# A change to a kernel

A Trainium2 kernel in Tile. Each change is traced through the code before it is run; then its result is given, and at the end why.

## The inputs

From the reference program:

~~~python
kernel_name = 'mk_gps_d1_gnn_r8_a1f707'
~~~

The reference program's inputs, by name, type and shape:

~~~text
x: float32 [1250, 512]
src: int32 [40000]
dst: int32 [40000]
edge_attr_20: float32 [40000, 20]
edge_attr_3: float32 [40000, 3]
edge_weight: float32 [40000]
L0_gnn_W_in2f_s: float32 [128, 128]
L0_gnn_W_in2f_v: float32 [128, 128]
L0_gnn_Wf1: float32 [20, 128]
L0_gnn_bf1: float32 [128]
L0_gnn_Wf2: float32 [128, 768]
L0_gnn_bf2: float32 [768]
L0_gnn_W1_s: float32 [256, 128]
L0_gnn_W1_v: float32 [256, 128]
L0_gnn_W2_s: float32 [128, 128]
L0_gnn_W2_v: float32 [128, 128]
L0_mix_Wq: float32 [512, 512]
L0_mix_bq: float32 [512]
L0_mix_Wk: float32 [512, 512]
L0_mix_bk: float32 [512]
L0_mix_Wv: float32 [512, 512]
L0_mix_bv: float32 [512]
L0_mix_Wo: float32 [512, 512]
L0_mix_bo: float32 [512]
L0_mix_gamma: float32 [512]
L0_mix_beta: float32 [512]
L0_ffn_router_w: float32 [8, 512]
L0_ffn_w_gate: float32 [8, 512, 1024]
L0_ffn_w_up: float32 [8, 512, 1024]
L0_ffn_w_down: float32 [8, 1024, 512]
~~~

## The kernel

This version passes the check below. Parts that the changes do not touch are left out, as marked.

~~~python
import math
from contextlib import ExitStack
import concourse.bass as bass
import concourse.tile as tile
from concourse import mybir
from concourse.masks import make_identity
from concourse.ap import dram_disjoint_views
from concourse._compat import with_exitstack
F32 = mybir.dt.float32
F32R = mybir.dt.float32r
BF16 = mybir.dt.bfloat16
F16 = mybir.dt.float16
I32 = mybir.dt.int32
AF = mybir.ActivationFunctionType
OP = mybir.AluOpType
AX = mybir.AxisListType
PSUM = bass.MemoryType.PSUM
DRAM = bass.MemoryType.DRAM
P = 128
N = 1250
D = 512
C = 128
E = 40000
NT = (N + P - 1) // P
NCH = (E + P - 1) // P
GC = 4
GL = 8
LE = GL * P
NG = (E + LE - 1) // LE
WN = 42
R1 = N + P
OV = 6 * P
RO = 3 * R1
RS = 39 * P
MW = 8 * 128 + 16
RBF = 20
NH = 8
NE = 8
HID = 1024
NB = 3
SB = NT
NS = NE * SB
LN_EPS = 1e-5
# ... lines 44 to 46 left out
BIG = 1.0e30
NPIECES = [(0, 512), (512, 1024), (1024, N)]
def rows(t):
    return min(P, N - t * P)
@with_exitstack
def gps_layer(ctx: ExitStack, tc: tile.TileContext, a, out):
    nc = tc.nc
    V, S, T, G = nc.vector, nc.scalar, nc.tensor, nc.gpsimd
    consts = ctx.enter_context(tc.tile_pool(name="consts", bufs=1))
    dram = ctx.enter_context(tc.tile_pool(name="dram", bufs=1, space=DRAM))
    def row_bcast(pool, name, width):
        t = pool.tile([P, width], F32, name=name + "_b")
        nc.sync.dma_start(t, bass.AP(tensor=a[name].tensor, offset=a[name].offset,
                                     ap=[[0, P], [1, width]]))
        return t
    x = consts.tile([P, NT, D], F32, name="x")
    S.preload_act_table_set("natural_log_exp_and_others")
    ident = consts.tile([P, P], F32, name="ident")
    make_identity(nc, ident)
    jp = consts.tile([P, P], I32, name="jp")
    G.iota(jp, pattern=[[1, P]], base=0, channel_multiplier=-1)
    lower = consts.tile([P, P], F32, name="lower")
    V.tensor_scalar(lower, jp, 0.0, None, op0=OP.is_lt)
    trash_i = consts.tile([P, 1], I32, name="trash_i")
    G.iota(trash_i, pattern=[[0, 1]], base=N, channel_multiplier=1)
    trash = consts.tile([P, 1], F32, name="trash")
    V.tensor_copy(trash, trash_i)
    place = consts.tile([P, 1], F32, name="place")
    V.tensor_scalar(place, trash, -float(N), None, op0=OP.add)
    one = consts.tile([P, 1], F32, name="one")
    V.memset(one, 1.0)
    trash1 = consts.tile([P, 1], F32, name="trash1")
    V.tensor_scalar(trash1, trash, 1.0, None, op0=OP.add)
    num_i = consts.tile([P, P], I32, name="num_i")
    G.iota(num_i, pattern=[[1, P]], base=0, channel_multiplier=0)
    num = consts.tile([P, P], F32, name="num")
    V.tensor_copy(num, num_i)
    before = consts.tile([P, P], BF16, name="before")
    V.tensor_scalar(before, jp, 0.0, None, op0=OP.is_gt)
    ones_b = consts.tile([P, P], BF16, name="ones_b")
    V.memset(ones_b, 1.0)
    first_i = consts.tile([P, NE], I32, name="first_i")
    G.iota(first_i, pattern=[[SB * P, NE]], base=0, channel_multiplier=0)
    first_slot = consts.tile([P, NE], F32, name="first_slot")
    V.tensor_copy(first_slot, first_i)
    e_i = consts.tile([P, NE], I32, name="e_i")
    G.iota(e_i, pattern=[[-1, NE]], base=NE, channel_multiplier=0)
    e_rank = consts.tile([P, NE], F32, name="e_rank")
    V.tensor_copy(e_rank, e_i)
    zd = dram.tile([N, D], F32, name="zd")
    table = dram.tile([N, D], F32, name="table")
    tab3 = dram.tile([3, N, D], BF16, name="tab3")
    sums = dram.tile([RS, MW], F32, name="sums")
    sum_views = dram_disjoint_views(sums, 3)
    f_hi = dram.tile([RBF, NCH * P], F32, name="f_hi")
    f_lo = dram.tile([RBF, NCH * P], F32, name="f_lo")
    rel_d = dram.tile([NG, LE], BF16, name="rel_d")
    to_d = dram.tile([P, NCH], F16, name="to_d")
    yb_d = dram.tile([9, NCH * P], BF16, name="yb_d")
    def rsqrt(pool, r, v, width, n=P):
        y = pool.tile([P, width], F32, name="rs_y")
        S.activation(y[:n], v, AF.Ln)
        S.activation(y[:n], y[:n], AF.Exp, scale=-0.5)
        h = pool.tile([P, width], F32, name="rs_h")
        V.tensor_mul(h[:n], y[:n], y[:n])
        V.tensor_mul(h[:n], h[:n], v)
        V.tensor_scalar(h[:n], h[:n], -0.5, 1.5, op0=OP.mult, op1=OP.add)
        V.tensor_mul(r, y[:n], h[:n])
    def norm_stats(pool, src):
        mv = pool.tile([P, NT, 2], F32, name="mv")
        V.memset(mv, 1.0)
        for t in range(NT):
            n = rows(t)
            st = pool.tile([P, 6], F32, name="bnst", bufs=3)
            V.bn_stats(st[:n], src[:n, t, :])
            V.bn_aggr(mv[:n, t, :], st[:n])
        ve = pool.tile([P, NT], F32, name="ve")
        V.tensor_scalar(ve, mv[:, :, 1], LN_EPS, None, op0=OP.add)
        r = pool.tile([P, NT], F32, name="rstd")
        rsqrt(pool, r, ve, NT)
        return mv, r
    def normed(dst, src, mv, r, t):
        n = rows(t)
        V.tensor_scalar(dst, src, mv[:n, t, 0:1], r[:n, t:t + 1],
                        op0=OP.subtract, op1=OP.mult)
    def softplus_shifted(pool, dst, src, n, w, bias=None, scale=1.0):
        b = 0.0 if bias is None else bias
        u = pool.tile([P, w], F32, name="sp_u")
# ... lines 135 to 137 left out
        r = pool.tile([P, w], F32, name="sp_r")
# ... lines 139 to 145 left out
    epool = ep.enter_context(tc.tile_pool(name="epool", bufs=1))
    ry0 = epool.tile([P, NCH], F32, name="ry0")
    yc = epool.tile([P, NCH, 3], F32, name="yc")
    to_f = epool.tile([P, NCH], F32, name="to_f")
    row_i = epool.tile([P, NCH], I32, name="row_i")
    jb_i = epool.tile([1, NG], I32, name="jb_i")
    bad_i = epool.tile([1, 1], I32, name="bad_i")
    p2s = ExitStack()
    k2 = {}
    def edge_constants():
        p2 = p2s.enter_context(tc.tile_pool(name="p2", bufs=1, side="right"))
        k2['w1r'] = w1r = p2.tile([96, C], F32, name="w1r")
# ... lines 158 to 165 left out
        k2['w1s'] = w1s = p2.tile([96, C], F32R, name="w1s")
# ... lines 167 to 169 left out
        for k in range(3):
            st = p2.tile([96, LE], F32R, name=f"st{k}")
# ... lines 172 to 174 left out
        k2['w2r'] = w2r = p2.tile([P, 4 * C], F32, name="w2r")
# ... lines 176 to 178 left out
        k2['w2s'] = w2s = p2.tile([P, 2, 4 * C], F32R, name="w2s")
# ... lines 180 to 182 left out
        k2['b2r'] = b2r = p2.tile([64, 4 * C], F32, name="b2r")
# ... lines 184 to 188 left out
        k2['b2s'] = b2s = p2.tile([64, 4 * C], F32R, name="b2s")
        V.tensor_copy(b2s, b2r)
        V.tensor_sub(b2s[32:64], b2r[32:64], b2s[32:64].bitcast(F32))
        k2['half'] = half = p2.tile([P, 1], F32, name="half")
        V.memset(half, 0.5)
        wn_i = p2.tile([P, 1], I32, name="wn_i")
        k2['win_no'] = win_no = p2.tile([P, 1], F32, name="win_no")
# ... lines 196 to 199 left out
        sel_f = p2.tile([9, 3, WN], F32, name="sel_f")
        k2['sel'] = sel = p2.tile([9, 3, WN], BF16, name="sel")
# ... lines 202 to 206 left out
    ones_r = epool.tile([P, P], F32R, name="ones_r")
    PASSES = ((1, 0), (0, 1), (0, 0))
    with tc.tile_pool(name="p1", bufs=1) as p1, \
            tc.tile_pool(name="p1w", bufs=2) as p1w, \
            tc.tile_pool(name="ptw", bufs=2) as ptw, \
            tc.tile_pool(name="ps1", bufs=3, space=PSUM) as ps1, \
            tc.tile_pool(name="ps1k", bufs=2, space=PSUM) as ps1k, \
            tc.tile_pool(name="ps1c", bufs=1, space=PSUM) as ps1c, \
            ExitStack() as top, ExitStack() as kvx, \
            tc.manual_schedule():
        tc.keep_in_program_order(S.preload_act_table_set("natural_log_exp_and_others"))
        ps1kv = kvx.enter_context(tc.tile_pool(name="ps1kv", bufs=1, space=PSUM))
        gamma_b, beta_b = (p1.tile([P, D], F32, name=k + "_b") for k in ("gamma", "beta"))
        kvo = p1.tile([P, 2, 4, D], F32R, name="kvo")
        ksum = p1.tile([P, 4, 2], F32, name="ksum")
        bias_r = p1.tile([P, 2, D], F32R, name="bias_r")
        w_in = p1.tile([P, 2, 2, C], F32R, name="w_in")
        wk, wv = (p1.tile([P, 2, 4, D], F32R, name=k) for k in ("wk", "wv"))
        kv = p1.tile([P, 4, P], F32, name="kv")
        nil = p1.tile([1, 2 * (P + 2)], F32R, name="nil")
        vts = [p1.tile([P, 4, P + 2], F32, name=f"vt{k}") for k in range(2)]
        pkv = [ps1kv.tile([P, 2, P + 2], F32, name=f"pkv{k}") for k in range(2)]
        bad = p1.tile([P, 2], F32, name="bad")
        ZW = MW // 8
        zero = p1.tile([P, ZW], F32, name="zero")
        def zero_sums(k):
            nc.sync.dma_start(
                sums[k * P:(k + 1) * P, :].rearrange("p (j c) -> p j c", j=8),
                zero[:, None, :].to_broadcast([P, 8, ZW]))
        def start():
            to_i = p1.tile([P, 2, NCH], I32, name="to_i")
            nc.sync.dma_start(to_i[:, 1], a["to_n"])
            nc.sync.dma_start(to_i[:, 0], a["to_pc"])
            to_h = p1.tile([P, NCH], F16, name="to_h")
# ... lines 241 to 249 left out
            for k in range(2):
                T.matmul(pkv[k].rearrange("p j c -> p (j c)"), nil[:, :P], nil,
                         start=True, stop=False)
        def product(ps, n, lhs, rhs, b):
            h = slice(64 * (b // 2), 64 * (b // 2) + 64)
            T.matmul(ps[:n], ones_r[h, :n], bias_r[h, b % 2, :], start=True, stop=False)
            k = 0
            for l, r_ in PASSES:
                for j in range(4):
                    k += 1
                    T.matmul(ps[:n], lhs[:, l, j, :n], rhs[:, r_, j, :], start=False, stop=(k == 12))
        def blocks(k):
            if k == "Wo":
                return [a[k][j * P:(j + 1) * P, :] for j in range(4)]
            v = a[k][C:D, :].rearrange("(c i) f -> i c f", i=3)
            return [a[k][0:C, :]] + [v[i] for i in range(3)]
        def split_weights(parts, eng):
            raws = {}
            todo = [(dst, j, src) for dst, k in parts for j, src in enumerate(blocks(k))]
            for i in range(0, len(todo) + 2, 2):
                for k in (i, i + 1):
                    if k < len(todo):
                        raws[k] = p1w.tile([P, D], F32, name="w_raw", bufs=4)
# ... lines 273 to 280 left out
        def by_two(steps):
            for _ in steps:
                next(steps, None)
                yield
        def small_weights():
            w_raw = p1w.tile([P, 2, C], F32, name="w_in_raw", bufs=1)
            nc.sync.dma_start(w_raw[:, 0, :], a["W_in2f_s"])
            nc.sync.dma_start(w_raw[:, 1, :], a["W_in2f_v"])
            pb = top.enter_context(tc.tile_pool(name="pb", bufs=1, side="right"))
            b_raw = pb.tile([P, 2, D], F32, name="b_raw")
            G.memset(b_raw, 0.0)
            for b, k in enumerate(("bk", "bv", "bq", "bo")):
                for o in (0, 32):
                    o += 64 * (b // 2)
                    nc.sync.dma_start(b_raw[o:o + 1, b % 2, :],
                                      a[k].rearrange("(o d) -> o d", o=1))
            ones = pb.tile([P, P], F32, name="ones")
            V.memset(ones, 1.0)
            V.tensor_copy(ones_r, ones)
            yield
            yield
            S.copy(w_in[:, 0], w_raw)
            G.tensor_sub(w_in[:, 1], w_raw, w_in[:, 0].bitcast(F32))
            G.tensor_copy(bias_r, b_raw)
            for o in (32, 96):
                G.tensor_sub(bias_r[o:o + 32], b_raw[o:o + 32], bias_r[o:o + 32].bitcast(F32))
            top.close()
            yield
            for w, k in ((gamma_b, "gamma"), (beta_b, "beta")):
                nc.sync.dma_start(w, bass.AP(tensor=a[k].tensor, offset=a[k].offset,
                                             ap=[[0, P], [1, D]]))
            yield
            yield from by_two(directions())
            yield from features()
        def norm_steps(src, dst, n, k):
            bn = p1w.tile([P, 6], F32, name=k + "bn")
            mv1 = p1w.tile([P, 2], F32, name=k + "mv")
            V.bn_stats(bn[:n], src)
            V.bn_aggr(mv1[:n], bn[:n])
            ve, r1, y, h = (p1w.tile([P, 1], F32, name=k + v) for v in ("ve", "r1", "y", "h"))
            V.tensor_scalar(ve[:n], mv1[:n, 1:2], LN_EPS, None, op0=OP.add)
            S.activation(y[:n], ve[:n], AF.Ln)
            S.activation(y[:n], y[:n], AF.Exp, scale=-0.5)
            yield
            V.tensor_mul(h[:n], y[:n], y[:n])
            V.tensor_mul(h[:n], h[:n], ve[:n])
            V.tensor_scalar(h[:n], h[:n], -0.5, 1.5, op0=OP.mult, op1=OP.add)
            V.tensor_mul(r1[:n], y[:n], h[:n])
            V.tensor_scalar(dst, src, mv1[:n, 0:1], r1[:n], op0=OP.subtract, op1=OP.mult)
            yield
        def load_x(t):
            xin = p1w.tile([P, D], F32, name="xin", bufs=3)
            nc.sync.dma_start(xin[:rows(t)], a["x"][t * P:t * P + rows(t), :])
            return xin
        def by_feature(t, got):
            n = rows(t)
            zT = p1w.tile([P, 2, 4, P], F32R, name="zT", bufs=4)
            ps = ps1.tile([P, 4, P], F32, name="ps")
# ... lines 339 to 346 left out
            yield
            got.append(zT)
        def elu1(dst, ps, n):
            e = p1w.tile([P, D], F32, name="elu_e")
            S.activation(e[:n], ps[:n], AF.Exp)
            yield
            V.tensor_scalar(e[:n], e[:n], 1.0, None, op0=OP.min)
            V.scalar_tensor_tensor(dst, ps[:n], 0.0, e[:n], op0=OP.max, op1=OP.add)
            yield
        def node(t):
# ... lines 357 to 359 left out
            yield
            yield from norm_steps(xin[:n], x[:n, t, :], n, "x")
            got = []
            yield from by_feature(t, got)
            zT, = got
            pk = ps1k.tile([P, D], F32, name="pk")
            product(pk, n, zT, wk, 0)
            yield
            pv = ps1k.tile([P, D], F32, name="pk")
            product(pv, n, zT, wv, 1)
            kb = p1w.tile([P, D], F32, name="kb", bufs=4)
            yield from elu1(kb[:n], pk, n)
            vt = vts[t % 2]
            S.copy(vt[:n, :, :P], pv[:n].rearrange("p (j c) -> p j c", j=4))
            pt = ps1.tile([P, 4, C], F32, name="ps")
# ... lines 375 to 382 left out
            tb = p1w.tile([P, D], F32, name="tb")
# ... lines 384 to 387 left out
            for l in range(3):
                t3 = p1w.tile([P, D], BF16, name="t3", bufs=3)
# ... lines 390 to 395 left out
        def values_out():
# ... lines 397 to 403 left out
            for j in range(2):
                ws.append(p1w.tile([P, D], F32, name="w_raw", bufs=4))
                nc.sync.dma_start(ws[j], blocks("Wo")[j])
            yield
            pkt = ps1.tile([P, 4, P], F32, name="ps")
# ... lines 409 to 411 left out
            kvt = p1.tile([P, 4, P], F32, name="kvt")
            S.copy(kvt, pkt)
            yield
            for j in range(4):
                po = ps1.tile([P, D], F32, name="ps")
# ... lines 417 to 419 left out
                if j < 2:
                    ws.append(p1w.tile([P, D], F32, name="w_raw", bufs=4))
# ... lines 422 to 425 left out
        def queries(t):
# ... lines 427 to 430 left out
            pq = ps1k.tile([P, D], F32, name="pk")
            product(pq, n, zT, wq, 2)
            yield
            qf = p1w.tile([P, D], F32, name="kb", bufs=4)
# ... lines 435 to 438 left out
            def transposed():
                pt = psq.tile([P, 4, P], F32, name="pt")
                for j in range(4):
                    T.transpose(pt[:, j, :n], qf[:n, j * P:(j + 1) * P], ident[:n, :n])
                return pt
            pt = transposed()
            yield
            qT = p1w.tile([P, 4, P], F32, name="qT")
            S.copy(qT[:, :, :n], pt[:, :, :n])
            yield
            pden = ps1.tile([P, NH], F32, name="ps")
# ... lines 450 to 453 left out
            den = p1w.tile([P, NH], F32, name="den")
# ... lines 455 to 461 left out
            qT = p1w.tile([P, 2, 4, P], F32R, name="zT", bufs=4)
# ... lines 463 to 467 left out
            po = ps1k.tile([P, D], F32, name="pk")
            product(po, n, qT, kvo, 3)
            yield
            y = p1w.tile([P, D], F32, name="tb")
# ... lines 472 to 479 left out
        pos = p1.tile([P, 2], F16, name="pos")
        cnt = p1.tile([P, NCH, 4], F32, name="cnt")
        CB = P // 2
        pcs = ps1c.tile([P, 2, CB, 4], F32, name="pcs")
        QC = 10
        ids_of, eqs = {}, {}
        def counted(k):
            for j0, j1, lo, hi in ((0, 2, 0, NCH), (2, 3, 0, NCH - 1), (3, 4, 2, NCH)):
                u0, u1 = max(lo, k * CB), min(hi, (k + 1) * CB)
                S.copy(cnt[:, u0:u1, j0:j1], pcs[:, k % 2, u0 - k * CB:u1 - k * CB, j0:j1])
        def load_ids(q):
            lo, hi = max(q - 1, 0), min(q + QC + 2, NCH)
            ids = ptw.tile([P, (QC + 3) * P], F16, name="ids", bufs=3)
            nc.sync.dma_start(ids[:, :(hi - lo) * P],
                              bass.AP(tensor=to_d.tensor, offset=to_d.offset + lo * P,
                                      ap=[[0, P], [1, (hi - lo) * P]]))
            ids_of[q] = ids
        def compare(d):
            q = d // QC * QC
            lo = max(q - 1, 0)
            a0, a1 = max(d - 1, 0), min(d + 3, NCH)
            eq = ptw.tile([P, 4, P], F16, name="eq", bufs=2 * EQ)
            V.tensor_scalar(eq[:, :a1 - a0, :].rearrange("p c e -> p (c e)"),
                            ids_of[q][:, (a0 - lo) * P:(a1 - lo) * P],
                            to_f[:, d:d + 1], None, op0=OP.is_equal)
            eqs[d] = eq
            if d % QC == QC - 1 and d + 1 + 2 * QC < NCH:
                load_ids(d + 1 + 2 * QC)
        def count(d):
            eq, a0 = eqs.pop(d), max(d - 1, 0)
            for c, k in ((d, 0), (d - 1, 2), (d + 2, 3)):
                if 0 <= c < NCH:
                    w = 2 if k == 0 else 1
                    T.matmul(pcs[:, c // CB % 2, c % CB, k:k + w], eq[:, c - a0, :], pos[:, :w],
                             start=True, stop=True)
            if d % CB == 1 and d > CB:
                counted(d // CB - 1)
# ... lines 517 to 541 left out
        def targets():
            pt_ = top.enter_context(tc.tile_pool(name="pt", bufs=1, side="right"))
            own_i = pt_.tile([P, 2, NCH], I32, name="own_i")
            nc.sync.dma_start(own_i, bass.AP(tensor=a["base"].tensor, offset=a["base"].offset,
                                             ap=[[0, P], [1, 2 * NCH]]))
            two = pt_.tile([P, NCH], F32, name="two")
            V.tensor_scalar(two, cnt[:, :, 1], -0.5, place, op0=OP.mult, op1=OP.add)
            V.tensor_scalar(two, two, 0.0, None, op0=OP.is_gt)
            near = pt_.tile([P, NCH], F32, name="near")
# ... lines 551 to 557 left out
            many = pt_.tile([P, NCH], BF16, name="many")
            V.scalar_tensor_tensor(many, cnt[:, :, 0], 2.5, near, op0=OP.is_gt, op1=OP.add)
            pm = ps1.tile([P, NCH], F32, name="ps")
            T.matmul(pm, before, many, start=True, stop=True)
            pt = ps1.tile([P, NCH], F32, name="ps")
            T.matmul(pt, ones_b, many, start=True, stop=True)
            yield
            run = [pt_.tile([P, NCH], F32, name=f"run{k}") for k in range(2)]
            V.tensor_copy(run[0], pt)
            k, d = 0, 1
            while d < NCH:
                V.tensor_copy(run[1 - k][:, :d], run[k][:, :d])
                V.tensor_add(run[1 - k][:, d:], run[k][:, d:], run[k][:, :NCH - d])
                k, d = 1 - k, 2 * d
                yield
            slot = pt_.tile([P, NCH], F32, name="slot")
# ... lines 574 to 576 left out
            mx = pt_.tile([P, 1], F32, name="mx")
            V.tensor_scalar(mx, run[k][:, NCH - 1:], OV + 0.5, None, op0=OP.is_gt)
            bsum = pt_.tile([P, 1], F32, name="bsum")
            V.tensor_add(bsum, bad[:, 0:1], bad[:, 1:2])
            V.tensor_add(bsum, bsum, mx)
            bb = pt_.tile([P, 1], BF16, name="bb")
            V.tensor_copy(bb, bsum)
            pb = ps1.tile([P, 1], F32, name="ps")
            T.matmul(pb, ones_b, bb, start=True, stop=True)
            yield
            V.tensor_copy(bad_i, pb[0:1, :])
            own = pt_.tile([P, NCH], F32, name="own")
            base = pt_.tile([P, 2, NCH], F32, name="base")
# ... lines 590 to 606 left out
            yield
            top.close()
            yield from edge_constants()
        def directions():
            pd = top.enter_context(tc.tile_pool(name="pd", bufs=1, side="right"))
            wt = pd.tile([P, NCH], F32, name="wt")
# ... lines 613 to 618 left out
            for k in ("r_pc", "r_n"):
                r3 = pd.tile([P, NCH, 3], F32, name="r3")
                yb = pd.tile([P, 3, NCH], F32, name="yb")
# ... lines 622 to 628 left out
                ss = pd.tile([P, NCH], F32, name="ss")
                V.tensor_reduce(ss, sq, AX.X, OP.add)
                yield
                ir = pd.tile([P, NCH], F32, name="ir")
                rsqrt(pd, ir, ss, NCH)
                yield
                irb = ir[:, :, None].to_broadcast([P, NCH, 3])
                if k == "r_pc":
                    V.scalar_tensor_tensor(yc, r3, Y1 / Y0, irb, op0=OP.mult, op1=OP.mult)
                    yield
                    yield
                    continue
                V.scalar_tensor_tensor(yb.rearrange("p i c -> p c i"), r3,
                                       Y1 / Y0 / math.sqrt(3.0), irb, op0=OP.mult, op1=OP.mult)
                yield
                for l in range(3):
                    y3 = pd.tile([P, 3, NCH], BF16, name="y3", bufs=2)
# ... lines 646 to 651 left out
                    yield
            top.close()
            pd = top.enter_context(tc.tile_pool(name="pd", bufs=1, side="right"))
            fg_i = pd.tile([NG, LE], I32, name="fg_i")
# ... lines 656 to 659 left out
            fg = pd.tile([NG, LE], F32, name="fg")
            V.tensor_copy(fg, fg_i)
            yield
            jb = pd.tile([NG, 1], F32, name="jb")
# ... lines 664 to 667 left out
            rel = pd.tile([NG, LE], BF16, name="rel")
# ... lines 669 to 682 left out
            jb_r = p1.tile([1, NG], I32, name="jb_r")
            nc.sync.dma_start(jb_r, a["from_g"][:, 0:1].rearrange("g o -> o g"))
            yield
            jb_f = p1.tile([1, NG], F32, name="jb_f")
# ... lines 687 to 691 left out
            yield
            top.close()
        FP = 10
        FW = RBF * NCH // FP
        flat = [d.rearrange("k e -> (k e)").rearrange("(p w) -> p w", p=P)
                for d in (a["fT"], f_hi[:, :], f_lo[:, :])]
        def features():
            pfp = top.enter_context(tc.tile_pool(name="pf", bufs=3, side="right"))
            fs = {}
            for q in range(FP + 2):
                if q < FP:
                    fs[q] = [pfp.tile([P, FW], F32 if k == "fr" else F32R, name=k)
                             for k in ("fr", "fh", "fl")]
                    nc.sync.dma_start(fs[q][0], flat[0][:, q * FW:(q + 1) * FW])
                if 1 <= q <= FP:
                    fr, fh, fl = fs[q - 1]
                    S.copy(fh, fr)
                    G.tensor_sub(fl, fr, fh.bitcast(F32))
                if q >= 2:
                    cols = slice((q - 2) * FW, (q - 1) * FW)
                    nc.sync.dma_start(flat[1][:, cols], fs[q - 2][1].bitcast(F32))
                    nc.sync.dma_start(flat[2][:, cols], fs[q - 2][2].bitcast(F32))
                yield
            top.close()
            ready.append(True)
        EQ, ZF, ZS = 6, 1, 50
        R0 = 1
        jobs = []
        start()
        attending, ready = [], []
        def advance():
            done = [j for j in jobs if next(j, j) is j]
            for j in done:
                jobs.remove(j)
        zeros = iter(range(RS // P))
        at_round = [0]
        def rounds(k):
            for _ in range(k):
                advance()
                at_round[0] += 1
                if at_round[0] > ZF and (at_round[0] % 2 == 0 or at_round[0] > ZS):
                    z = next(zeros, None)
                    if z is not None:
                        zero_sums(z)
        jobs += [node(0), small_weights(), split_weights([(wk, "Wk"), (wv, "Wv")], V)]
        rounds(3)
        jobs += [node(1)]
        rounds(3)
        jobs.append(same_targets())
        for t in range(2, NT):
            jobs.insert(t, node(t))
            rounds(3)
        rounds(6)
        wq = p1.tile([P, 2, 4, D], F32R, name="wk")
        jobs.append(split_weights([(wq, "Wq")], G))
        rounds(6)
        jobs.append(values_out())
        rounds(2)
        with tc.tile_pool(name="psq", bufs=2, space=PSUM) as psq:
            for t in range(NT):
                jobs.append(queries(t))
                rounds(3)
                if t == 2:
                    attending.append(True)
            while jobs:
                rounds(1)
            for z in zeros:
# ... lines 759 to 761 left out
    with p2s, tc.tile_pool(name="ps2", bufs=2, space=PSUM) as ps2:
        p2x = ExitStack()
        p2w = p2x.enter_context(tc.tile_pool(name="p2w", bufs=2))
# ... lines 765 to 767 left out
        def load_group(g):
# ... lines 769 to 773 left out
            rb = p2w.tile([W3, LE], BF16, name="rb", bufs=3)
            nc.sync.dma_start(rb[:, :w], bass.AP(tensor=rel_d.tensor, offset=rel_d.offset + lo,
                                                 ap=[[0, W3], [1, w]]))
            yr = p2w.tile([9, LE], BF16, name="yr", bufs=3)
            nc.sync.dma_start(yr[:, :w], yb_d[:, lo:lo + w])
            j = nc.values_load(jb_i[0:1, g:g + 1], engines=[mybir.EngineType.SP],
                               min_val=0, max_val=N - WN,
                               skip_runtime_bounds_check_because="it is clamped to that above")
            t3 = p2w.tile([W3, D], BF16, name="t3", bufs=3)
            tv = p2w.tile([W3, C], F32, name="tv", bufs=3)
# ... lines 784 to 788 left out
        def hots_start(g):
            _, rb, _, _, _ = groups[g]
            w = min(LE, NCH * P - g * LE)
            ha = p2w.tile([W3, LE], BF16, name="ha")
            V.tensor_scalar(ha[:, :w], rb[:, :w], win_no[:W3], None, op0=OP.is_equal)
            hb = p2w.tile([W3, LE], F32, name="hb")
            hots[g] = (ha, hb)
        def half_w(hg):
            return min(GC * P, NCH * P - hg * GC * P)
        def hots_y(hg):
            g, o = hg // 2, (hg % 2) * GC * P
            w = half_w(hg)
            ha, hb = hots[g]
            yr = groups[g][2]
            py = ps2.tile([P, GC * P], F32, name="ph", bufs=1)
            T.matmul(py[:W3, :w], sel.rearrange("k i n -> k (i n)"), yr[:, o:o + w],
                     start=True, stop=True)
            pyb[hg] = py
        def hots_b(hg):
            g, o = hg // 2, (hg % 2) * GC * P
            w = half_w(hg)
            ha, hb = hots[g]
            V.tensor_mul(hb[:, o:o + w], ha[:, o:o + w], pyb.pop(hg)[:W3, :w])
        def hidden_units(hg):
            st, o = groups[hg // 2][0], (hg % 2) * GC * P
            w = half_w(hg)
            ph = ps2.tile([P, GC * P], F32, name="ph", bufs=1)
            T.matmul(ph[:, :w], w1s, st[:, o:o + w], start=True, stop=True)
            u = p2w.tile([P, GC * P], F32, name="u")
            S.activation(u[:, :w], ph[:, :w], AF.Abs)
            yield
            h = p2w.tile([P, GC * P], F32, name="h")
            V.tensor_scalar(h[:, :w], ph[:, :w], 0.0, None, op0=OP.max)
            S.activation(u[:, :w], u[:, :w], AF.Exp, scale=-1.0)
            yield
            S.activation(u[:, :w], u[:, :w], AF.Ln, bias=half, scale=0.5)
            yield
            G.tensor_add(h[:, :w], h[:, :w], u[:, :w])
            yield
            yield
            hs = p2w.tile([P, 2, GC * P], F32R, name="hs", bufs=4)
            S.copy(hs[:, 0, :w], h[:, :w])
            yield
            V.tensor_sub(hs[:, 1, :w], h[:, :w], hs[:, 0, :w].bitcast(F32))
            hidden[hg] = hs
        def products(c):
            hg, k = divmod(c, GC)
            g = hg // 2
            cols = slice(k * P, (k + 1) * P)
            eo = slice((c % GL) * P, (c % GL + 1) * P)
            pw = ps2.tile([P, 4, C], F32, name="pw")
            hs = hidden[hg]
            pwf = pw.rearrange("p j f -> p (j f)")
            T.matmul(pwf, ones_r[0:64], b2s, start=True, stop=False)
            for x_, y_ in ((1, 0), (0, 1), (0, 0)):
                T.matmul(pwf, hs[:, x_, cols], w2s[:, y_], start=False, stop=(x_ + y_ == 0))
            filt[c] = pw
            pg = ps2.tile([P, 4, C], F32, name="pg")
            _, _, _, t3, tv = groups[g]
            ha, hb = hots[g]
            T.matmul(pg.rearrange("p j f -> p (j f)"), ha[:, eo], t3, start=True, stop=True)
            took[c] = pg
        def dots(hg, k):
            c = hg * GC + k
            if c >= NCH:
                return
            if k == 0:
                dotp[hg] = ps2.tile([P, GC, C], F32, name="pd")
            eo = slice((c % GL) * P, (c % GL + 1) * P)
            T.matmul(dotp[hg][:, k, :], hots[hg // 2][1][:, eo], groups[hg // 2][4],
                     start=True, stop=True)
        scaled, whole = {}, {}
        def scale(c):
            w = p2w.tile([P, 4, C], F32, name="w", bufs=3)
            S.activation(w, filt.pop(c), AF.Copy, scale=ry0[:, c:c + 1])
            scaled[c] = w
        def messages(c):
            w, pg, pd = scaled.pop(c), took.pop(c), dotp[c // GC]
            m = p2w.tile([P, 9 * C + 16], F32, name="m", bufs=5)
            mb = m[:, :9 * C].rearrange("p (j f) -> p j f", j=9)
            G.tensor_copy(m[:, 9 * C:], to_f[:, c:c + 1].to_broadcast([P, 16]))
            V.tensor_mul(mb[:, 0:2, :], pg[:, 0:1, :].to_broadcast([P, 2, C]), w[:, 0:2, :])
            V.tensor_mul(mb[:, 6:9, :], pg[:, 1:4, :], w[:, 3:4, :].to_broadcast([P, 3, C]))
            V.tensor_mul(mb[:, 2, :], pd[:, c % GC, :], w[:, 2, :])
            V.tensor_scalar(mb[:, 3, :], mb[:, 0, :], yc[:, c, 0:1], None, op0=OP.mult)
            whole[c] = m
        def added(c):
            m = whole.pop(c)
            mb = m[:, :9 * C].rearrange("p (j f) -> p j f", j=9)
            for i in (1, 2):
                S.activation(mb[:, 3 + i, :], mb[:, 0, :], AF.Copy, scale=yc[:, c, i:i + 1])
            G.indirect_dma_start(
                out=sum_views[c % 3][:, :],
                out_offset=bass.IndirectOffsetOnAxis(ap=row_i[:, c:c + 1], axis=0),
                in_=m[:, C:], in_offset=None, compute_op=OP.add)
        NHG = (NCH + GC - 1) // GC
        with tc.manual_schedule():
# ... lines 886 to 893 left out
            for hg in range(3):
                for _ in hidden_units(hg):
                    pass
# ... lines 897 to 901 left out
            for c in range(NCH):
# ... lines 903 to 912 left out
                if k == 0 and hg + 3 < NHG:
                    running.append(hidden_units(hg + 3))
                running = [r for r in running if next(r, r) is not r]
                if k == 0 and hg % 2 == 0 and hg // 2 + 1 < NG:
                    hots_start(hg // 2 + 1)
# ... lines 918 to 921 left out
            added(NCH - 1)
        p2x.close()
        pl = p2x.enter_context(tc.tile_pool(name="pl", bufs=2))
        def add_first(o, idc, k, dst):
            px = ps2.tile([P, P], F32, name="ph", bufs=1)
            idb = pl.tile([P, P], F32, name="idb")
            V.tensor_copy(idb, idc.to_broadcast([P, P]))
            T.transpose(px, idb, ident)
            same = pl.tile([P, P], F32, name="same")
            V.tensor_scalar(same, px, idc, None, op0=OP.is_equal)
            scr = pl.tile([P, P], F32, name="scr")
            cn = pl.tile([P, 1], F32, name="cn")
            V.scalar_tensor_tensor(scr, px, idc, lower, op0=OP.is_equal, op1=OP.mult, accum_out=cn)
            off = pl.tile([P, 1], F32, name="off")
            V.tensor_sub(off, trash, idc)
            V.scalar_tensor_tensor(off, cn, 0.5, off, op0=OP.is_gt, op1=OP.mult)
            ri = pl.tile([P, 1], I32, name="ri")
            V.scalar_tensor_tensor(ri, off, float(k * R1), idc, op0=OP.add, op1=OP.add)
            acc = pl.tile([P, MW], F32, name="acc")
            V.memset(acc[:, 8 * C:], 0.0)
            for hf in range(2):
                pa = ps2.tile([P, 4 * C], F32, name="pw")
                T.matmul(pa, same, o[:, hf * 512:(hf + 1) * 512], start=True, stop=True)
                S.copy(acc[:, hf * 512:(hf + 1) * 512], pa)
            G.indirect_dma_start(out=dst[:, :],
                                 out_offset=bass.IndirectOffsetOnAxis(ap=ri[:, 0:1], axis=0),
                                 in_=acc, in_offset=None, compute_op=OP.add)
        with tc.manual_schedule():
            late = []
            for b in range(OV // P):
                o = pl.tile([P, MW], F32, name="o", bufs=OV // P)
                nc.sync.dma_start(o, sums[RO + b * P:RO + (b + 1) * P, :])
                late.append(o)
            for b, o in enumerate(late):
                idc = pl.tile([P, 1], F32, name="idc")
# ... lines 957 to 959 left out
        with tc.If(bad_v > 0):
            zs = pl.tile([P, MW], F32, name="zs")
            V.memset(zs, 0.0)
            nc.sync.dma_start(sums[:, :].rearrange("(t p) c -> p t c", p=P),
                              zs[:, None, :].to_broadcast([P, RS // P, MW]))
            fr = pl.tile([RBF + 1, P], F32, name="fr_s")
            V.memset(fr, 1.0)
            one_r = pl.tile([1, P], F32, name="one_s")
            V.memset(one_r, 1.0)
            with tc.For_i(0, NCH, 1) as c:
                nc.sync.dma_start(fr[:RBF, :], a["fT"][:, bass.ds(c * P, P)])
                fi = pl.tile([P, 1], I32, name="fi_s")
                nc.sync.dma_start(fi, a["from_g"].rearrange("g e -> (g e)")[bass.ds(c * P, P)]
                                  .rearrange("(p o) -> p o", o=1))
                yk, rk, tk = (pl.tile([P, w], F32, name=f"{k}_s")
# ... lines 975 to 978 left out
                ph = ps2.tile([P, P], F32, name="ph", bufs=1)
                T.matmul(ph, w1r[:RBF + 1, :], fr, start=True, stop=True)
                u, h = (pl.tile([P, P], F32, name=f"{k}_s") for k in ("u", "h"))
# ... lines 982 to 985 left out
                pw = ps2.tile([P, 4, C], F32, name="pw")
                T.matmul(pw.rearrange("p j f -> p (j f)"), h, w2r, start=True, stop=False)
                T.matmul(pw.rearrange("p j f -> p (j f)"), one_r, b2r[0:1], start=False, stop=True)
                w = pl.tile([P, 4, C], F32, name="w_s")
                S.activation(w, pw, AF.Copy, scale=rk)
                g = pl.tile([P, 4, C], F32, name="g_s")
# ... lines 992 to 994 left out
                m = pl.tile([P, 9, C], F32, name="m_s")
                dot = pl.tile([P, C], F32, name="dot_s")
# ... lines 997 to 1009 left out
    with tc.tile_pool(name="p3", bufs=1) as p3, \
            tc.tile_pool(name="p3w", bufs=2) as p3w, \
            tc.tile_pool(name="ps3", bufs=8, space=PSUM) as ps3:
        w1 = p3.tile([P, 2, 2, C], F32, name="w1")
        nc.sync.dma_start(w1[:, 0], a["W1_s"].rearrange("(f k) c -> f k c", k=2))
        nc.sync.dma_start(w1[:, 1], a["W1_v"].rearrange("(f k) c -> f k c", k=2))
        w2 = p3.tile([P, 2, C], F32, name="w2")
# ... lines 1017 to 1019 left out
        for t in range(NT):
            n = rows(t)
            ld = [p3w.tile([P, 8, C], F32, name=f"s{k}") for k in range(3)]
# ... lines 1023 to 1028 left out
            sT = p3w.tile([P, 8, P], F32, name="sT")
            for hf in range(2):
                pt = ps3.tile([P, 4, P], F32, name="ps")
# ... lines 1032 to 1034 left out
            p1t = ps3.tile([P, 4, P], F32, name="ps")
# ... lines 1036 to 1040 left out
            h = p3w.tile([P, 4, P], F32, name="h")
            softplus_shifted(p3w, h[:, 0, :n], p1t[:, 0, :n], n, P, scale=i1)()
            V.tensor_scalar(h[:, 1:4, :n], p1t[:, 1:4, :n], i1, None, op0=OP.mult)
            po = ps3.tile([P, 4, C], F32, name="ps")
# ... lines 1045 to 1050 left out
    with tc.tile_pool(name="p4", bufs=1) as p4, \
            tc.tile_pool(name="p4w", bufs=2) as p4w, \
            tc.tile_pool(name="ps4", bufs=8, space=PSUM) as ps4:
        spare = p4.tile([P, D], F32, name="spare")
        V.memset(spare, 0.0)
        nc.sync.dma_start(out[N:N + P, :], spare)
        rw = p4.tile([P, 4, NE], F32, name="rw")
        nc.sync.dma_start(rw, a["rwT"].rearrange("(j p) e -> p j e", p=P))
        lg = p4.tile([P, NT, NE], F32, name="lg")
        V.memset(lg, 0.0)
        mv, r = norm_stats(p4w, x)
        for t in range(NT):
            n = rows(t)
            z = p4w.tile([P, D], F32, name="z")
# ... lines 1065 to 1067 left out
            pt = ps4.tile([P, 4, P], F32, name="ps")
            for j in range(4):
                T.transpose(pt[:, j, :n], z[:n, j * P:(j + 1) * P], ident[:n, :n])
            zT = p4w.tile([P, 4, P], F32, name="zT")
            S.copy(zT[:, :, :n], pt[:, :, :n])
            pl = ps4.tile([P, NE], F32, name="ps")
# ... lines 1074 to 1079 left out
        dmy_i = p4.tile([P, NT], I32, name="dmy_i")
        G.iota(dmy_i, pattern=[[P, NT]], base=1, channel_multiplier=1)
        tok = p4.tile([P, NT], F32, name="tok")
        V.tensor_copy(tok, dmy_i)
        valid = p4.tile([P, NT], F32, name="valid")
        V.tensor_scalar(valid, tok, float(N), None, op0=OP.is_le)
        oh = p4.tile([P, 2, NT, NE], F32, name="oh")
        def best(l, k):
            top = p4.tile([P, NT], F32, name=f"top{k}")
            V.tensor_reduce(top, l, AX.X, OP.max)
            eq = p4.tile(shape, F32, name=f"eq{k}")
            V.tensor_tensor(eq, l, top[:, :, None].to_broadcast(shape), OP.is_equal)
            V.tensor_mul(eq, eq, rank)
            first = p4.tile([P, NT], F32, name=f"first{k}")
            V.tensor_reduce(first, eq, AX.X, OP.max)
            V.tensor_tensor(oh[:, k], rank, first[:, :, None].to_broadcast(shape), OP.is_equal)
            return top
        top1 = best(lg, 0)
        lg2 = p4.tile(shape, F32, name="lg2")
        V.scalar_tensor_tensor(lg2, oh[:, 0], -BIG, lg, op0=OP.mult, op1=OP.add)
        top2 = best(lg2, 1)
        gate = p4.tile([P, 2, NT], F32, name="gate")
# ... lines 1102 to 1108 left out
        mb = p4.tile([P, NT + 1, NE], BF16, name="mb")
        V.memset(mb, 0.0)
        V.tensor_add(mb[:, :NT], oh[:, 0], oh[:, 1])
        pos = ps4.tile([P, NT + 1, NE], F32, name="ps")
        T.matmul(pos, before, mb, start=True, stop=False)
# ... lines 1114 to 1117 left out
        slots = p4.tile(shape, F32, name="slots")
        V.tensor_add(slots, pos[:, :NT], first_slot[:, None, :].to_broadcast(shape))
        cnt = p4.tile([1, NE], F32, name="cnt")
        V.tensor_copy(cnt, pos[0:1, NT, :])
        V.tensor_mul(oh, oh, slots[:, None].to_broadcast([P, 2, NT, NE]))
        slot = p4.tile([P, 2, NT], F32, name="slot")
        V.tensor_reduce(slot, oh, AX.X, OP.add)
        si = p4.tile([P, 2, NT], I32, name="si")
        V.tensor_copy(si, slot)
        ri = p4.tile([P, 2, NT], I32, name="ri")
        V.tensor_scalar(ri, si, P - 1, None, op0=OP.bitwise_and)
        V.tensor_scalar(si, si, 7, None, op0=OP.arith_shift_right)
        row = p4.tile([P, 2, NT], F32, name="row")
        blk = p4.tile([P, 2, NT], F32, name="blk")
        V.tensor_copy(row, ri)
        V.tensor_copy(blk, si)
        idv = p4.tile([P, NT], F32, name="idv")
        V.tensor_mul(idv, tok, valid)
        with tc.tile_pool(name="p4t", bufs=1) as p4t:
            at_row = p4t.tile([P, 2 * NT, P], F32, name="at_row")
            at_blk = p4t.tile([P, 2, NT, NS], F32, name="at_blk")
            id_blk = p4t.tile([P, 2 * NT, NS], F32, name="id_blk")
# ... lines 1140 to 1151 left out
            pid = ps4.tile([P, NS], F32, name="ps")
            for i in range(2 * NT):
                T.matmul(pid, at_row[:, i, :], id_blk[:, i, :], start=(i == 0), stop=(i == 2 * NT - 1))
            pwt = ps4.tile([P, NS], F32, name="ps")
# ... lines 1156 to 1158 left out
        wts = p4.tile([P, NS], F32, name="wts")
        V.tensor_copy(wts, pwt)
        ids = p4.tile([P, NS], F32, name="ids")
        V.tensor_copy(ids, pid)
        idg = p4.tile([P, NS], I32, name="idg")
        V.tensor_scalar(idg, ids, -1.0, 0.0, op0=OP.add, op1=OP.max)
        off = p4.tile([P, NS], F32, name="off")
        V.tensor_scalar(off, ids, 0.0, trash1, op0=OP.is_equal, op1=OP.mult)
        ida = p4.tile([P, NS], I32, name="ida")
        V.scalar_tensor_tensor(ida, ids, -1.0, off, op0=OP.add, op1=OP.add)
        def gather_rows(dst, idx):
            G.indirect_dma_start(out=dst, out_offset=None, in_=zd[:, :],
                                 in_offset=bass.IndirectOffsetOnAxis(ap=idx, axis=0))
        def add_rows(src, idx):
            G.indirect_dma_start(out=out, out_offset=bass.IndirectOffsetOnAxis(ap=idx, axis=0),
                                 in_=src, in_offset=None, compute_op=OP.add)
        with tc.tile_pool(name="p5w", bufs=10) as p5w, \
                tc.tile_pool(name="p5r", bufs=3) as p5r, \
                tc.tile_pool(name="p5", bufs=1) as p5, \
                tc.tile_pool(name="p5x", bufs=2) as p5x:
            def piece(src):
                raw = p5r.tile([P, src.shape[1] * src.shape[2]], F32, name="raw")
                nc.sync.dma_start(raw.rearrange("p (j f) -> p j f", j=src.shape[1]), src)
                hl = p5w.tile([P, 2, raw.shape[1]], F32R, name="hl")
                S.copy(hl[:, 0], raw)
                V.tensor_sub(hl[:, 1], raw, hl[:, 0].bitcast(F32))
                return hl.rearrange("p h (j f) -> p h j f", j=src.shape[1])
            PASSES = ((1, 0), (0, 1), (0, 0))
            CAP = NB * P
            for e in range(NE):
                xT = p5x.tile([P, 2, 4, CAP], F32R, name="xT")
                for b in range(NB):
                    s = e * SB + b
                    xg = p4w.tile([P, D], F32, name="xg", bufs=4)
                    gather_rows(xg, idg[:, s:s + 1])
                    pt = ps4.tile([P, 4, P], F32, name="ps")
# ... lines 1195 to 1199 left out
                act = p5.tile([P, 2, 8, CAP], F32R, name="act")
                for c in range(4):
# ... lines 1202 to 1204 left out
                    for h in range(2):
                        q = 2 * c + h
                        hs = slice(h * P, (h + 1) * P)
                        pg, pu = (ps4.tile([P, 512], F32, name="ps") for _ in range(2))
# ... lines 1209 to 1215 left out
                        sl = p4w.tile([P, CAP], F32, name="sl")
# ... lines 1217 to 1222 left out
                for b in range(NB):
                    s = e * SB + b
                    cols = slice(b * P, (b + 1) * P)
                    py = ps4.tile([P, D], F32, name="ps")
# ... lines 1227 to 1232 left out
                    y = p4w.tile([P, D], F32, name="y", bufs=3)
                    S.activation(y, py, AF.Copy, scale=wts[:, s:s + 1])
                    add_rows(y, ida[:, s:s + 1])
        nbf = p4.tile([1, NE], F32, name="nbf")
        nbi = p4.tile([1, NE + 1], I32, name="nbi")
# ... lines 1238 to 1241 left out
        mx = p4.tile([1, 1], F32, name="mx")
# ... lines 1243 to 1245 left out
        with tc.If(most > NB), tc.tile_pool(name="p6", bufs=1) as p6:
            for e in range(NE):
                nb = nc.values_load(nbi[0:1, e:e + 1], min_val=0, max_val=SB)
                with tc.For_i(NB, nb, 1) as b:
                    wg, wu = (p6.tile([P, 4, HID], F32, name=k) for k in ("wg", "wu"))
                    wd = p6.tile([P, 8, D], F32, name="wd")
                    for w, k in ((wg, "w_gate"), (wu, "w_up"), (wd, "w_down")):
                        nc.sync.dma_start(w, a[k][e].rearrange("(j p) f -> p j f", p=P))
                    gi, ai = (p6.tile([P, 1], I32, name=k) for k in ("gi", "ai"))
                    wt = p6.tile([P, 1], F32, name="wt1")
                    for d, s in ((gi, idg), (ai, ida), (wt, wts)):
                        V.tensor_copy(d, s[:, bass.ds(b + e * SB, 1)])
                    xg = p6.tile([P, D], F32, name="xg")
                    gather_rows(xg, gi[:, 0:1])
                    pt = ps4.tile([P, 4, P], F32, name="ps")
                    for j in range(4):
                        T.transpose(pt[:, j, :], xg[:, j * P:(j + 1) * P], ident)
                    xT = p6.tile([P, 4, P], F32, name="xT")
                    S.copy(xT, pt)
                    act = p6.tile([P, 8, P], F32, name="act")
                    for q in range(8):
                        hs = slice(q * P, (q + 1) * P)
                        pg, pu = (ps4.tile([P, P], F32, name="ps") for _ in range(2))
# ... lines 1269 to 1273 left out
                    py = ps4.tile([P, D], F32, name="ps")
                    for q in range(8):
                        T.matmul(py, act[:, q, :], wd[:, q, :], start=(q == 0), stop=(q == 7))
                    y = p6.tile([P, D], F32, name="y")
                    V.tensor_scalar(y, py, wt, None, op0=OP.mult)
                    add_rows(y, ai[:, 0:1])
def kernel(**inputs):
# ... lines 1281 to 1284 left out
    def by_chunk(v, fill):
        v = v.reshape(E, -1)
        padded = np.full((NCH * P, v.shape[1]), fill, v.dtype)
        padded[:E] = v
        return np.ascontiguousarray(
            padded.reshape(NCH, P, v.shape[1]).transpose(1, 0, 2)).reshape(P, -1)
    def in_order(v, n, fill):
        v = v.reshape(E, -1)
        padded = np.full((n, v.shape[1]), fill, v.dtype)
        padded[:E] = v
        return padded
# ... lines 1296 to 1326 left out
    a = {k[3:]: nc.dram_tensor(k, v.shape, mybir.dt.from_np(v.dtype), kind="ExternalInput").ap()
         for k, v in arrays.items()}
    out = nc.dram_tensor("out", (N + P, D), F32, kind="ExternalOutput").ap()
# ... lines 1330 to 1334 left out
~~~

## The check

Each version is built for the chip and then run in the instruction-level simulator with its race detector on. The run must end, and the outputs must be finite and agree with the reference within bounds. A version can fail by a data race, a semaphore race, a deadlock, NaN or inf, wrong values, a read of memory that it has not written, or a refusal by the build. The simulator fills memory that was never written with NaN and refuses most reads of bytes that still belong to an earlier tile. Tile gives a tile its slot at its first write; tiles of one tag take their slots in the order in which the code first writes them, while other ready work may be reordered; a deadlock over slots is found when the kernel is built.

## Change 1, to the kernel above

~~~diff
--- before.py
+++ after.py
@@ -278,10 +278,6 @@
                         raw = raws.pop(k)
                         S.copy(dst[:, 0, j, :], raw)
                         eng.tensor_sub(dst[:, 1, j, :], raw, dst[:, 0, j, :].bitcast(F32))
-        def by_two(steps):
-            for _ in steps:
-                next(steps, None)
-                yield
         def small_weights():
             w_raw = p1w.tile([P, 2, C], F32, name="w_in_raw", bufs=1)
             nc.sync.dma_start(w_raw[:, 0, :], a["W_in2f_s"])
@@ -310,8 +306,14 @@
                 nc.sync.dma_start(w, bass.AP(tensor=a[k].tensor, offset=a[k].offset,
                                              ap=[[0, P], [1, D]]))
             yield
-            yield from by_two(directions())
-            yield from features()
+            with tc.tile_pool(name="pf", bufs=2, side="right") as pf:
+                feats = features(pf)
+                for _ in directions():
+                    next(feats, None)
+                    yield
+                for _ in feats:
+                    yield
+            ready.append(True)
         def norm_steps(src, dst, n, k):
             bn = p1w.tile([P, 6], F32, name=k + "bn")
             mv1 = p1w.tile([P, 2], F32, name=k + "mv")
@@ -629,10 +631,9 @@
                 ss = pd.tile([P, NCH], F32, name="ss")
                 V.tensor_reduce(ss, sq, AX.X, OP.add)
                 yield
-                ir = pd.tile([P, NCH], F32, name="ir")
-                rsqrt(pd, ir, ss, NCH)
-                yield
-                irb = ir[:, :, None].to_broadcast([P, NCH, 3])
+                rsqrt(pd, ss, ss, NCH)
+                yield
+                irb = ss[:, :, None].to_broadcast([P, NCH, 3])
                 if k == "r_pc":
                     V.scalar_tensor_tensor(yc, r3, Y1 / Y0, irb, op0=OP.mult, op1=OP.mult)
                     yield
@@ -691,14 +692,17 @@
             V.tensor_copy(jb_i, jb_f)
             yield
             top.close()
-        FP = 10
+        FP = 20
         FW = RBF * NCH // FP
         flat = [d.rearrange("k e -> (k e)").rearrange("(p w) -> p w", p=P)
                 for d in (a["fT"], f_hi[:, :], f_lo[:, :])]
-        def features():
-            pfp = top.enter_context(tc.tile_pool(name="pf", bufs=3, side="right"))
+        def features(pfp):
             fs = {}
             for q in range(FP + 2):
+                if q >= 2:
+                    cols = slice((q - 2) * FW, (q - 1) * FW)
+                    nc.sync.dma_start(flat[1][:, cols], fs[q - 2][1].bitcast(F32))
+                    nc.sync.dma_start(flat[2][:, cols], fs[q - 2][2].bitcast(F32))
                 if q < FP:
                     fs[q] = [pfp.tile([P, FW], F32 if k == "fr" else F32R, name=k)
                              for k in ("fr", "fh", "fl")]
@@ -707,13 +711,7 @@
                     fr, fh, fl = fs[q - 1]
                     S.copy(fh, fr)
                     G.tensor_sub(fl, fr, fh.bitcast(F32))
-                if q >= 2:
-                    cols = slice((q - 2) * FW, (q - 1) * FW)
-                    nc.sync.dma_start(flat[1][:, cols], fs[q - 2][1].bitcast(F32))
-                    nc.sync.dma_start(flat[2][:, cols], fs[q - 2][2].bitcast(F32))
-                yield
-            top.close()
-            ready.append(True)
+                yield
         EQ, ZF, ZS = 6, 1, 50
         R0 = 1
         jobs = []
@@ -891,9 +889,11 @@
             for hg in range(2):
                 hots_y(hg)
                 hots_b(hg)
-            for hg in range(3):
-                for _ in hidden_units(hg):
-                    pass
+            first = [hidden_units(hg) for hg in range(2)]
+            while first:
+                first = [f for f in first if next(f, f) is not f]
+            for _ in hidden_units(2):
+                pass
             for k in range(GC):
                 dots(0, k)
             products(0)
~~~

### Trace

1. The diff, in order.
 - `by_two` is removed. It was a generator helper that took two steps of `directions()` per round.
 - `small_weights` now opens pool `pf` (bufs=2, right side of SBUF) itself. It steps `features(pf)` once per step of `directions()`, drains the rest, closes `pf` and then appends to `ready`.
 - In `directions`, tile `ir` goes, and `rsqrt(pd, ss, ss, NCH)` writes over its own input.
 - `FP` goes from 10 to 20, so `FW` halves. `features` takes its pool as an argument and stores before it allocates. Its `top.close()` and `ready.append` leave.
 - The edge-phase prologue runs `hidden_units(0)` and `(1)` in lockstep, then `(2)` alone. This touches PSUM tag `ph` (bufs=1) and SBUF tags `u`, `h` (bufs=2) and `hs` (bufs=4).

2. Are there users of `by_two` left? The printed caller was `yield from by_two(directions())`, which is replaced. `features`, `FP`, `flat` and `ready` are closure names assigned before the first `rounds(3)` runs any generator body, so each is bound in time.

3. Pool nesting on the right side. The `pb` pool ends with `top.close()` before this point. Then `pf` opens. The first step of `directions()` enters `pd` through `top`, its middle `top.close()` drops it, a second `pd` enters, and the last `top.close()` drops that. Only after this does the `with` leave `pf`. The order is last in, first out.
 Could `targets` push `pt` in between, so that a `top.close()` in `directions` shuts it? Part of `same_targets` is left out, but the signal it could read, `ready`, is still appended after both generators end and now after `pf` closes. The protection is the same as the one that guarded `top` before.

4. If `directions()` is shorter than the 22 steps of `features`, the second loop `for _ in feats: yield` finishes them. If it is longer, `next(feats, None)` returns None harmlessly. All 20 pieces are stored either way, and `while jobs: rounds(1)` runs the job to its end.

5. Space. `NCH` = 313 and `RBF*NCH` = 6260, so `FW` = 313 and a piece takes 1252 bytes. `pf` is 2 × 3 × 1252 = 7512 bytes, against 3 × 3 × 2504 = 22536 before, but it now stands beside `pd`.
 The printed tiles of the first `pd` are `wt` 1252, `r3` 3756, `yb` 3756, `ss` 1252, `rs_y` and `rs_h` 2504, and `y3` 2 × 1878 = 3756. That makes 16276, or 23788 with `pf`. The second `pd` prints `fg_i` 4096, `fg` 4096, `rel` 2048 and the small `jb`.
 For comparison, `p2` opens on the same side while `p1` is still open, and its printed tiles hold 12288 for the three `st`, 4096 for `w2s`, 3 × 2048 and more, about 24 KB. Lines of `directions` are left out, including whatever `sq` is, so the exact total cannot be formed. The printed part does not exceed what that side already carries.

6. In-place `rsqrt` with r = v = `ss`. The order is: Ln reads v into `rs_y`; Exp runs in place; `h = y*y`; `h = h*v`, the last read of v; `h*-0.5+1.5`; then `V.tensor_mul(r, y[:n], h[:n])`. The final multiply reads only y and h, so v is dead when `ss` is overwritten. The write after the ScalarE read of `ss` is ordered through y, and Tile tracks it too. `irb` then broadcasts `ss`, a finished value. The second trip's `ss` takes the single slot after the first trip's `yc` product, which is earlier in the code. The old name `ir` has no other printed use; lines 622-628 and 646-651 are left out.

7. `features` with two slots.
 - Trip q=0 loads fr0.
 - Trip 1 loads fr1, copies fh0 and subtracts fl0.
 - Trip 2 stores fh0 and fl0, loads fr2 into fr0's slot (its last reader, the subtract, was in trip 1), and copies fh1.
 - Trip 3 stores piece 1, loads fr3, and fh2 takes fh0's slot, whose store came in trip 2.
 - Trip 11 does the same with pieces 9, 11 and 10.
 - Trip 20 stores 18 and processes 19; trip 21 stores 19.

 Every release depends only on earlier instructions, so two slots suffice without a cycle. The skill states that a DMA's own queue does not order completion, but each store waits on its producer and each reuse on the store's completion through Tile's semaphores.

8. Index coverage: columns run from 0 to 20 × 313 = 6260, exactly the width of `flat` (20 × 40064 / 128 = 6260). No remainder stays unwritten in `f_hi` or `f_lo`. The stores use `bitcast(F32)` into F32, so there is no cast on the sync queue. `S.copy` and `G.tensor_sub` touch SBUF only, so GpSimd stays off PSUM.

9. The lockstep prologue. Trip 1 of hg 0: matmul into `ph0`, Abs into `u0`, yield. Trip 1 of hg 1: matmul into `ph1`, same tag with bufs=1, then Abs into `u1`. Trip 2 of hg 0: `V.tensor_scalar(h[:, :w], ph[:, :w], ...)` reads `ph0`.
 So `ph1` is first written, in code order, before the last read of `ph0`. Does that close a cycle?
 - TensorE: mm0, mm1. ScalarE: Abs0, Abs1, Exp0, Exp1. VectorE: max0, max1.
 - mm1 needs Abs0 and max0. Abs0 needs mm0. max0 needs mm0, Abs0 (another engine's access to the same bank) and a free `h` slot.
 - `h` has two slots and hg 0 is its first user. Nothing max0 needs stands behind mm1 on any queue.
 - Abs1 waits for mm1, and Exp0 stands behind Abs1 on ScalarE, but max0 waits for neither.

 Engine by engine there is no cycle, only a pause of TensorE.

10. That step holds if `tc.manual_schedule()` keeps order per engine. If it handed out slots in one global code order, mm1 would stall before max0 is placed and the build would report a deadlock. The semantics known are that a tile gets its slot at first write and that other ready work may go ahead; max0 is ready work. The Trainium skill does not say how manual order treats this, so it remains the main doubt.

11. The other tags in the lockstep: `u0` and `u1` fill two slots, `h0` and `h1` two, and `hs0`, `hs1` two of four. hg 2 starts after both generators end, so its `u`, `h` and `ph` reuse slots whose readers are already issued. A third generator in lockstep would have put Abs2 ahead of Exp0 on ScalarE while needing `u0`'s slot, but only two are taken. `hidden[0..2]` are all set before `products(0)`.

12. PSUM collision and values. mm1 on `ph0`'s bank waits for both Abs0 and max0, so no two engines share the bank at once. `start=True` gives the fresh result. The arithmetic of each hg is unchanged.

13. Weighing. No certain fault appears in the printed lines. The riskiest new access is mm1 into the single `ph` slot, closed by max0 needing nothing that stands behind mm1. Next comes right-side space while `pf` and `pd` coexist. The forecast is a pass, with a build-time slot deadlock as the first alternative and a lack of space as the second.

Verdict before the run: it passes the check (chance of passing: 64 in 100).

### Result

The version passed the check.

## Why change 1 passed

A near version deadlocked:

~~~text
DeadlockException: Deadlock detected!
Tile u_4203 (needed by I-4204, InstActivation from kernel.py::816) is waiting for a slot of tag 'u' (without tag= or offset=, a tile's tag is its name) of pool 'p2w' (bufs=2); all of that tag's slots are held by u_4195, u_4199.
Tile t3_4466 (needed by I-4468, InstDMACopy from kernel.py::783) is waiting for a slot of tag 't3' (without tag= or offset=, a tile's tag is its name) of pool 'p2w' (bufs=3); all of that tag's slots are held by t3_4158, t3_4176, t3_4253.
[cut]
~~~

From that version to this one:

~~~diff
--- before.py
+++ after.py
@@ -700,4 +700,8 @@
             fs = {}
             for q in range(FP + 2):
+                if q >= 2:
+                    cols = slice((q - 2) * FW, (q - 1) * FW)
+                    nc.sync.dma_start(flat[1][:, cols], fs[q - 2][1].bitcast(F32))
+                    nc.sync.dma_start(flat[2][:, cols], fs[q - 2][2].bitcast(F32))
                 if q < FP:
                     fs[q] = [pfp.tile([P, FW], F32 if k == "fr" else F32R, name=k)
@@ -708,8 +712,4 @@
                     S.copy(fh, fr)
                     G.tensor_sub(fl, fr, fh.bitcast(F32))
-                if q >= 2:
-                    cols = slice((q - 2) * FW, (q - 1) * FW)
-                    nc.sync.dma_start(flat[1][:, cols], fs[q - 2][1].bitcast(F32))
-                    nc.sync.dma_start(flat[2][:, cols], fs[q - 2][2].bitcast(F32))
                 yield
         EQ, ZF, ZS = 6, 1, 50
@@ -890,7 +890,9 @@
                 hots_y(hg)
                 hots_b(hg)
-            first = [hidden_units(hg) for hg in range(3)]
+            first = [hidden_units(hg) for hg in range(2)]
             while first:
                 first = [f for f in first if next(f, f) is not f]
+            for _ in hidden_units(2):
+                pass
             for k in range(GC):
                 dots(0, k)
~~~

The place that could most easily have broken is the prologue: `ph` has `bufs=1`, `u` and `h` have two slots each, and `first = [hidden_units(hg) for hg in range(2)]` keeps two generators live. The second matmul waits for the first `ph`'s two readers, the Abs and `V.tensor_scalar(h[:, :w], ph[:, :w], ...)`. Neither stands behind that matmul in a cycle. `for _ in hidden_units(2): pass` starts only when both earlier generators have ended, so its Abs takes a `u` whose last reader, `G.tensor_add(h[:, :w], h[:, :w], u[:, :w])`, is already earlier in the order.

With `range(3)`, the third Abs stands before the first Exp in the manual order, yet needs a slot of `u`. Both are held until the Exp, Ln and add that come later. The message says this: `u_4203`, needed by an `InstActivation`, waits on a tag with `bufs=2` held by `u_4195` and `u_4199`. The rule, that a slot is freed only after all accessors of its holder, comes from Tile; the message shows the two holders. The `t3` line is likely a consequence.

The store reorder in `features` is not named by the message. By the code, both orders fit two slots (old order alone: not run).

On a chip. No chip run of this version is shown, and a pass in the simulator leaves that open.

The trace in hindsight. The forecast was right. Steps 9 and 11 decided it, and step 11 described the near version's deadlock in advance: "Abs2 ahead of Exp0 on ScalarE while needing `u0`'s slot". Recounted: `FW` 313, `pf` 7512 bytes, printed tiles of the first `pd` 16276, together 23788, columns 6260.

Step 12 has a gap: "waits for both Abs0 and max0" does not cover Abs0 against max0, two readers of one bank. Tile serializes same-bank pairs of two engines within a tensor, so its conclusion stands.

Steps 3, 5 and 6 rest partly on left-out lines. Step 10 was an open guess about manual order. The pass settles that doubt and the space doubt for this build. The passing version has neither of the alternatives in step 13.

To carry over. When generators are interleaved under a manual schedule, count the live tiles per tag: with N in lockstep, each first write placed on an in-order engine before an access of the earlier holder, or before something that such an access waits for, needs its own slot. For a tag with fewer slots, check that the earlier holder's readers do not stand behind the waiting write.
